# A change to a kernel

A Trainium2 kernel in Tile. Each change is traced through the code before it is run; then its result is given, and at the end why.

## The kernel

This version passes the check below. Parts that the changes do not touch are left out, as marked.

~~~python
from collections import deque
from contextlib import ExitStack
import concourse.bass as bass
import concourse.tile as tile
from concourse import mybir
from concourse.masks import make_identity
from concourse._compat import with_exitstack
F32 = mybir.dt.float32
F32R = mybir.dt.float32r
I32 = mybir.dt.int32
AF = mybir.ActivationFunctionType
ALU = mybir.AluOpType
AX = mybir.AxisListType
PSUM = bass.MemoryType.PSUM
P = 128
C = 128
EPS = 1e-5
BLK = 512
NT = BLK // P
IMG = 64
DI = 64
NST = 16
DH = 32
NH = 4
NE = 8
ATT_SCALE = 1.0 / (128.0**0.5)
SCORE_MAX = 50.0
VALUE_MAX = 1e12
@with_exitstack
def conv_mamba_attn_moe_kernel(ctx: ExitStack, tc: tile.TileContext, t: dict):
    nc = tc.nc
    x, out = t["x"], t["out"]
    B, _, L = x.shape
    NB = L // BLK
    NTILE = L // P
    ROWS = BLK // IMG
    const = ctx.enter_context(tc.tile_pool(name="const", bufs=1))
    small = ctx.enter_context(tc.tile_pool(name="small", bufs=4))
    dram = ctx.enter_context(tc.tile_pool(name="dram", bufs=2, space=bass.MemoryType.DRAM))
    tsave = dram.tile([B, P, NTILE * C], F32, name="tsave", bufs=1)
    setup = ExitStack()
    scratch = setup.enter_context(tc.tile_pool(name="scratch", bufs=1))
    def load(name, shape=None, src=None, eng=nc.sync, pool=const):
        src = t[name] if src is None else src
        w = pool.tile(list(shape or src.shape), F32, name=f"w_{name}")
        eng.dma_start(out=w, in_=src)
        return w
    ident = const.tile([P, P], F32, name="ident")
    make_identity(nc, ident)
    ones = const.tile([1, P], F32, name="ones")
    nc.gpsimd.memset(ones, 1.0)
    mhalf = const.tile([P, NT], F32, name="mhalf")
    nc.gpsimd.memset(mhalf, -0.5)
    rev = const.tile([P, NE], F32, name="rev")
# ... lines 55 to 69 left out
    taps = const.tile([P, 9, P], F32, name="taps")
    for k in range(9):
        nc.vector.tensor_scalar_mul(taps[:, k, :], ident, fc1w[:, k : k + 1])
    inxc = const.tile([P, 2, P], F32, name="inxc")
# ... lines 74 to 76 left out
    amat = const.tile([P, NST], F32, name="amat")
    nc.scalar.activation(amat, alog, AF.Exp)
    nc.vector.tensor_scalar_mul(amat, amat, -1.0)
    wdt = const.tile([P, P], F32, name="wdt")
    crow = const.tile([P, C], F32, name="crow")
    general = const.tile([1, 1], I32, name="general")
    with (
        tc.tile_pool(name="bound", bufs=1) as bd,
        tc.tile_pool(name="ps_w", bufs=2, space=PSUM) as ps_w,
    ):
        pw = ps_w.tile([P, P], F32, name="pw")
        nc.tensor.matmul(pw, lhsT=xdt, rhs=dtT, start=True, stop=True)
        nc.vector.tensor_copy(wdt, pw)
        pw = ps_w.tile([P, P], F32, name="pw")
        nc.tensor.matmul(pw[0:1, :], lhsT=bvc, rhs=wp, start=True, stop=True)
        crow1 = bd.tile([1, C], F32, name="crow1")
        nc.vector.tensor_add(crow1, pw[0:1, :], bp)
        pw = ps_w.tile([P, P], F32, name="pw")
        nc.tensor.matmul(pw, lhsT=ones, rhs=crow1, start=True, stop=True)
        nc.vector.tensor_copy(crow, pw)
        sq = bd.tile([P, 2 * NH + 1], F32, name="sq")
        nc.vector.memset(sq, 0.0)
        bsq = bd.tile([DH, 2 * NH], F32, name="bsq")
        for i, (w, bias) in enumerate(((wqn, bqn), (wkn, bkn))):
            for h in range(NH):
                r = slice(DH * h, DH * h + DH)
                pw = ps_w.tile([P, P], F32, name="pw")
                nc.tensor.matmul(pw[0:DH, 0:DH], lhsT=w[:, r], rhs=w[:, r], start=True, stop=True)
                g = bd.tile([DH, DH], F32, name="g", bufs=2)
                nc.vector.tensor_copy(g, pw[0:DH, 0:DH])
                pw = ps_w.tile([P, P], F32, name="pw")
# ... lines 108 to 114 left out
        g = bd.tile([P, C], F32, name="gv")
        nc.vector.tensor_mul(g, wv, wv)
        nc.vector.tensor_reduce(sq[:, 2 * NH : 2 * NH + 1], g, AX.X, ALU.add)
        col1 = bd.tile([P, 1], F32, name="col1")
        nc.vector.memset(col1, 1.0)
        pw = ps_w.tile([P, P], F32, name="pw")
        nc.tensor.matmul(pw[0:1, 0 : 2 * NH + 1], lhsT=col1, rhs=sq, start=True, stop=True)
        norm = bd.tile([1, 2 * NH + 1], F32, name="norm")
        nc.vector.tensor_copy(norm, pw[0:1, 0 : 2 * NH + 1])
        pw = ps_w.tile([P, P], F32, name="pw")
        nc.tensor.matmul(pw[0:1, 0 : 2 * NH], lhsT=col1[0:DH, :], rhs=bsq, start=True, stop=True)
        bnorm = bd.tile([1, 2 * NH], F32, name="bnorm")
        nc.vector.tensor_copy(bnorm, pw[0:1, 0 : 2 * NH])
        power = bd.tile([1, 4 * NH], F32, name="power")
        nc.gpsimd.memset(power[:, 0 : 2 * NH], 0.125)
        nc.gpsimd.memset(power[:, 2 * NH :], 0.5)
        wn = bd.tile([1, 2 * NH], F32, name="wn")
        nc.gpsimd.tensor_tensor(wn, norm[:, 0 : 2 * NH], power[:, 0 : 2 * NH], ALU.pow)
        nc.gpsimd.tensor_tensor(bnorm, bnorm, power[:, 2 * NH :], ALU.pow)
        most = bd.tile([1, 2 * NH], F32, name="most")
        nc.vector.scalar_tensor_tensor(most, wn, 1.001 * float(C) ** 0.5, bnorm, ALU.mult, ALU.add)
        score = bd.tile([1, NH], F32, name="score")
        nc.vector.tensor_mul(score, most[:, 0:NH], most[:, NH:])
        fine = bd.tile([1, NH + 1], F32, name="fine")
# ... lines 139 to 142 left out
        ok = bd.tile([1, 1], F32, name="ok")
        nc.vector.tensor_reduce(ok, fine, AX.X, ALU.min)
        nc.vector.tensor_scalar(ok, ok, -1.0, 1.0, ALU.mult, ALU.add)
        nc.vector.tensor_copy(general, ok)
    setup.close()
    def any_scores(whole, tok):
        wq, wk, bq, bk, bv, bp = (load(k, pool=whole) for k in ("wq", "wk", "bq", "bk", "bv", "bp"))
        def normalised(src, psum):
            st = small.tile([P, NT, 6], F32, name="st")
            mv = small.tile([P, NT, 2], F32, name="mv")
# ... lines 153 to 156 left out
            rs = small.tile([P, NT], F32, name="rs")
            nc.gpsimd.tensor_scalar_add(rs, mv[:, :, 1], EPS)
            nc.gpsimd.tensor_tensor(rs, rs, mhalf, ALU.pow)
            xt = tok.tile([P, NT, C], F32, name="xt")
# ... lines 161 to 165 left out
        def transposed(src, psum):
            ps = psum.tile([P, BLK], F32, tag="work", name="ps_t")
            for j in range(NT):
                nc.tensor.transpose(ps[:, j * P : (j + 1) * P], src[:, j, :], ident)
            return ps
        def summed(ps, terms):
            for i, (lhsT, rhs) in enumerate(terms):
                nc.tensor.matmul(ps, lhsT=lhsT, rhs=rhs, start=i == 0, stop=i == len(terms) - 1)
        def experts(o, t_tok, xf, lg):
            if True:
                with (
                    tc.tile_pool(name="moe", bufs=2) as moe,
                    tc.tile_pool(name="ps_ex", bufs=2, space=PSUM) as ps_ex,
                    tc.tile_pool(name="ps_moe", bufs=2, space=PSUM) as psum,
                ):
                    wide = [P, NTILE, NE]
                    def routed(name, last=NE):
                        return moe.tile([P, NTILE, last], F32, name=name, bufs=1)
# ... lines 184 to 192 left out
                    def largest(src, tag):
                        top, f, pick = routed(f"top{tag}", 1), routed(f"f{tag}", 1), routed(f"pick{tag}")
                        nc.vector.tensor_reduce(top, src, AX.X, ALU.max)
                        nc.vector.tensor_tensor(pick, src, top.to_broadcast(wide), ALU.is_equal)
                        nc.vector.tensor_mul(pick, pick, revb)
                        nc.vector.tensor_reduce(f, pick, AX.X, ALU.max)
                        nc.vector.tensor_tensor(pick, pick, f.to_broadcast(wide), ALU.is_equal)
                        return top, pick
# ... lines 201 to 210 left out
                    for i in range(NB):
                        for j in range(NT):
                            k = NT * i + j
                            ex = ps_ex.tile([P, NE, C], F32, name="ex")
# ... lines 215 to 226 left out
                        ps = psum.tile([P, BLK], F32, tag="work", name="ps_p")
# ... lines 228 to 231 left out
                        prT = moe.tile([NE, BLK], F32, name="prT")
                        nc.scalar.copy(prT, ps[0:NE, :])
                        ps = psum.tile([P, BLK], F32, tag="work", name="ps_f")
                        nc.tensor.matmul(ps, lhsT=eb8, rhs=prT, start=True, stop=False)
# ... lines 236 to 240 left out
                        res = moe.tile([P, BLK], F32, name="res")
                        nc.scalar.copy(res, ps)
                        nc.sync.dma_start(out=o[:, i * BLK : (i + 1) * BLK], in_=res)
        def layer1_any(o, t_tok, xa):
            with ExitStack() as es:
                att = es.enter_context(tc.tile_pool(name="att", bufs=1))
                qT = [att.tile([P, L], F32, name=f"qT{hp}") for hp in range(2)]
                kT = [att.tile([P, L], F32, name=f"kT{hp}") for hp in range(2)]
                v = att.tile([P, NTILE, NH, 2 * DH], F32, name="v")
                nc.gpsimd.memset(v[:, :, :, DH:], 1.0)
                lg = att.tile([P, NTILE, NE], F32, name="lg")
                with tc.tile_pool(name="ps_qkv", bufs=4, space=PSUM) as psum:
                    for i in range(NB):
                        s = slice(i * BLK, (i + 1) * BLK)
                        for hp in range(2):
                            for dst, w, bias in ((qT, wq, bq), (kT, wk, bk)):
                                ps = psum.tile([P, BLK], F32, tag="work", name="ps_qk")
# ... lines 258 to 261 left out
                        ps = psum.tile([P, NT, NH, DH], F32, tag="work", name="ps_v")
# ... lines 263 to 268 left out
                xf = whole.tile([P, L], F32, tag="xcm", name="xf")
                with (
                    tc.tile_pool(name="sm", bufs=2) as sm,
                    tc.tile_pool(name="ps_sc", bufs=3, space=PSUM) as ps_sc,
                    tc.tile_pool(name="ps_av", bufs=1, space=PSUM) as ps_av,
                    tc.tile_pool(name="ps_att", bufs=1, space=PSUM) as psum,
                ):
                    def row_max(qb):
                        mx = sm.tile([P, NH, NT, NB], F32, name="mx")
                        for hp in range(2):
                            for j in range(NT):
                                k = NT * qb + j
                                for kb in range(NB):
                                    sc = ps_sc.tile([P, 2, BLK], F32, tag="sc", name="sc1")
# ... lines 283 to 293 left out
                        neg = sm.tile([P, NH, NT], F32, name="neg")
                        nc.vector.tensor_reduce(neg, mx, AX.X, ALU.max, negate=True)
                        for h in range(NH):
                            r = 64 * (h % 2) + DH
                            ps = psum.tile([P, BLK], F32, tag="work", name="ps_m")
# ... lines 299 to 306 left out
                    def attended(qb, sums):
                        s = slice(qb * BLK, (qb + 1) * BLK)
                        for hp in range(2):
                            av = ps_av.tile([P, BLK], F32, name="av")
                            for k in range(NTILE):
                                sc = ps_sc.tile([P, 2, BLK], F32, tag="sc", name="sc2")
# ... lines 313 to 318 left out
                                pT = sm.tile([P, 2, BLK], F32, name="pT")
# ... lines 320 to 326 left out
                            avs = sm.tile([P, BLK], F32, name=f"avs{hp}")
                            nc.scalar.copy(avs, av)
                            sums.append(avs)
                    def closed(qb, sums):
                        ao = tok.tile([P, NT, NH, DH], F32, name="ao", bufs=1)
                        for j in range(NT):
                            ps = psum.tile([P, NH, 2 * DH], F32, tag="work", name="ps_a")
# ... lines 334 to 338 left out
                            rden = small.tile([P, NH, 1], F32, name="rden")
# ... lines 340 to 343 left out
                        aT = sm.tile([P, BLK], F32, name="aT", bufs=1)
                        nc.scalar.copy(aT, transposed(ao.rearrange("p j h d -> p j (h d)"), psum))
                        ps = psum.tile([P, NT, C], F32, tag="work", name="ps_o")
                        for j in range(NT):
                            summed(ps[:, j, :], [(aT[:, j * P : (j + 1) * P], wp), (ones, bp)])
                        tt = t_tok[:, NT * qb : NT * (qb + 1), :]
                        nc.vector.tensor_add(tt, ps, tt)
                        nc.scalar.copy(xf[:, qb * BLK : (qb + 1) * BLK], normalised(tt, psum))
                        ps = psum.tile([P, NT, NE], F32, tag="work", name="ps_r")
                        for j in range(NT):
# ... lines 354 to 362 left out
                    for _ in row_max(0):
                        pass
                    for qb in range(NB):
                        ahead = row_max(qb + 1) if qb + 1 < NB else iter(())
                        sums = []
                        for _ in attended(qb, sums):
                            next(ahead, None)
                        for _ in ahead:
                            pass
                        closed(qb, sums)
# ... lines 373 to 375 left out
    def queued(ins):
        e = ins.ins.engine
        if e in last:
            tc.add_manual_dep(
                ins.ins, last[e],
                mybir.DependencyInfo(mybir.DependencyClass.NoSync, mybir.DependencyReason.DATA),
                reason="order",
            )
        last[e] = ins.ins.name
        return ins
    class Queue:
        def __init__(self, engine):
            self.engine = engine
        def __getattr__(self, name):
            op = getattr(self.engine, name)
            return lambda *args, **kw: queued(op(*args, **kw))
# ... lines 392 to 394 left out
    def mm(out, lhsT, rhs, start=True, stop=True):
        tensor.matmul(out, lhsT=lhsT, rhs=rhs, start=start, stop=stop)
    def summed(ps, terms):
        for i, (lhsT, rhs) in enumerate(terms):
            mm(ps, lhsT, rhs, i == 0, i == len(terms) - 1)
    outgoing = []
    def send(out, in_, slots=1):
        outgoing.append([slots, out, in_])
    def flush():
        for entry in outgoing:
            entry[0] -= 1
            if entry[0] == 0:
                sync.dma_start(out=entry[1], in_=entry[2])
        outgoing[:] = [entry for entry in outgoing if entry[0]]
    main = ExitStack()
    def pool(name, bufs=1, space=None):
        return main.enter_context(
            tc.tile_pool(name=name, bufs=bufs, **({} if space is None else {"space": space}))
        )
# ... lines 414 to 416 left out
    def work(lane, shape=None):
        return ps_work.tile(shape or [P, BLK], F32, tag=f"work{lane}", name=f"ps_{lane}")
    def tmp(lane, name, shape=None):
        return side.tile(shape or [P, BLK], F32, tag=f"tmp{lane}", name=name, bufs=4)
    def transposed(lane, src):
        ps = work(lane)
        for j in range(NT):
            tensor.transpose(ps[:, j * P : (j + 1) * P], src[:, j, :], ident)
        return ps
    def by_tile(src):
        return src.rearrange("p (j c) -> p j c", c=P)
    def normalised(lane, src):
        st = small.tile([P, NT, 6], F32, name=f"st{lane}")
        mv = small.tile([P, NT, 2], F32, name=f"mv{lane}")
# ... lines 431 to 434 left out
        rs = small.tile([P, NT], F32, name=f"rs{lane}")
        vector.tensor_scalar_add(rs, mv[:, :, 1], EPS)
        shift = small.tile([P, NT], F32, name=f"shift{lane}")
# ... lines 438 to 452 left out
    IMAGE = "p (r w) -> p r w"
    def load_x(src, i, name):
        xs = side.tile([P, BLK], F32, tag="xs", name=name, bufs=4)
        sync.dma_start(out=xs, in_=src[:, i * BLK : (i + 1) * BLK])
        return xs
    def group_norm(b):
        gst = small.tile([P, NB, 6], F32, name="gst", bufs=1)
        ahead = [load_x(x[b], i, "xg") for i in range(2)]
        yield
        yield
        for i in range(0, NB, 2):
            now = ahead
            if i + 2 < NB:
                ahead = [load_x(x[b], i + 2 + u, "xg") for u in range(2)]
            yield
            for u in range(2):
                vector.bn_stats(out=gst[:, i + u, :], in_=now[u])
            yield
        gmv = small.tile([P, 2], F32, name="gmv", bufs=1)
# ... lines 472 to 475 left out
        gm = small.tile([P, 1], F32, name="gm", bufs=2)
        vector.tensor_copy(gm, ps[:, 0:1])
        gd = small.tile([P, 1], F32, name="gd", bufs=1)
        vector.tensor_sub(gd, gmv[:, 0:1], gm)
        gv = small.tile([P, 1], F32, name="gv", bufs=1)
# ... lines 481 to 485 left out
        gr = small.tile([P, 1], F32, name="gr", bufs=2)
# ... lines 487 to 490 left out
    def first_norm(b, i, lane):
# ... lines 492 to 503 left out
        y0 = mix.tile([P, ROWS + 2, IMG + 2], F32, name="y0", bufs=4)
# ... lines 505 to 508 left out
        if i == 0:
            gpsimd.memset(y0[:, 0, inner], 0.0)
        else:
            above = y0_of[b, i - 1]
            scalar.activation(
                above[:, ROWS + 1, inner], ps[:, 0, :], AF.Identity, bias=lnb, scale=lnw
            )
            gpsimd.tensor_copy(y0[:, 0, inner], above[:, ROWS, inner])
        if i == NB - 1:
            gpsimd.memset(y0[:, ROWS + 1, inner], 0.0)
        y0_of[b, i] = y0
        yield
    def y0_rows(b, i, dr=1, dc=1):
        return y0_of[b, i][:, dr : dr + ROWS, dc : dc + IMG]
    def conv(b, i):
        cm = tmp("Y", "cm")
        h = work("Y") if b == 0 else cm
        hr = h.rearrange(IMAGE, w=IMG)
        def tap(k):
            y0 = y0_rows(b, i, k // 3, k % 3)
            w = fc1w[:, k : k + 1]
            if b == 0:
                mm(hr, taps[:, k, :], y0, k == 0, k == 8)
            elif k == 0:
                vector.tensor_scalar(hr, y0, w, fc1b, ALU.mult, ALU.add)
            else:
                vector.scalar_tensor_tensor(hr, y0, w, hr, ALU.mult, ALU.add)
        for k in range(0, 9, 2):
# ... lines 537 to 568 left out
        xn = mix.tile([P, 3 + BLK], F32, name="xn", bufs=3)
        scalar.activation(xn[:, 3:], ps, AF.Identity, bias=lnb, scale=lnw)
        if i == 0:
            gpsimd.memset(xn[:, 0:3], 0.0)
        else:
            gpsimd.tensor_copy(xn[:, 0:3], xn_of[b, i - 1][:, BLK : BLK + 3])
        xn_of[b, i] = xn
        pairs = mix.tile([P, 2, 2 + BLK], F32, name="pairs")
# ... lines 577 to 586 left out
    def inputs(b, i, p):
# ... lines 588 to 598 left out
        xin = mix.tile([P, BLK], F32, name="xin", bufs=2)
        scalar.activation(xin, ps, AF.Silu, bias=cb)
        zs = mix.tile([P, BLK], F32, name="zs", bufs=4)
# ... lines 602 to 609 left out
        bc = tmp("Y", "bc")[0:DI, :]
        scalar.copy(bc, pb[0:DI, :])
        bcd = dram.tile([2, NST, 2 * BLK], F32, name="bcd", bufs=4)
        send(bcd.rearrange("c n (k q) -> (c n k) q", k=2), bc)
# ... lines 614 to 618 left out
        delta = mix.tile([P, BLK], F32, name="delta", bufs=2)
# ... lines 620 to 622 left out
        du = mix.tile([P, BLK], F32, name="du", bufs=2)
# ... lines 624 to 632 left out
    states = [mix.tile([P, 2, NST], F32, name=f"state{k}") for k in range(2)]
    def fetched(b, i, p, n):
        bcd = in_of[b, i, p][4]
        w = mix.tile([P, 2, BLK], F32, name="rows", bufs=4)
        sync.dma_start(
            out=w.rearrange("p k q -> p (k q)"),
            in_=bcd[:, n, :][None].to_broadcast([DI, 2, 2 * BLK]),
        )
        return w
    def decayed(b, i, p, n):
        da = mix.tile([P, BLK], F32, name="da", bufs=3)
        scalar.activation(da, in_of[b, i, p][2], AF.Exp, scale=amat[:, n : n + 1])
        return da
    def driven(b, i, p, n, w):
        du = in_of[b, i, p][3]
        h = mix.tile([P, BLK], F32, name="h", bufs=3)
        vector.tensor_mul(h, w[:, 0, :], du)
        return h
    def scan(b, i, p, n, w, da, h):
        vector.tensor_tensor_scan(
            out=h, data0=da, data1=h, initial=0.0 if i == 0 else states[b % 2][:, p, n : n + 1],
            op0=ALU.mult, op1=ALU.add,
        )
        hc = mix.tile([P, BLK], F32, name="hc", bufs=5)
        vector.tensor_mul(hc, w[:, 1, :], h)
        return hc
    def scanned(b, i, p, y):
        xin, zs, delta, du, bcd = in_of.pop((b, i, p))
        vector.scalar_tensor_tensor(xin, xin, dsk, y, ALU.mult, ALU.add)
        gpsimd.tensor_mul(zs, xin, zs)
        gated[b, i, p] = zs
    def turned_on(y, term, first, last):
        for j in range(NT):
            s = slice(j * P, (j + 1) * P)
            tensor.matmul(
                y[:, s], lhsT=term[:, s], rhs=ident, start=first and j == 0,
                stop=last and j == NT - 1, is_transpose=True,
            )
    def summed_up(b, i, p, y):
        scanned(b, i, p, y)
        done.add(("scan", b, i, p))
        if p == 1:
            lanes["X"].appendleft((("closed", b, i), closed(b, i), []))
    def turned_back(b, i, p, yT):
        y = ps_y.tile([P, BLK], F32, name="y")
        for j in range(NT):
            tensor.transpose(y[:, j * P : (j + 1) * P], yT[:, j * P : (j + 1) * P], ident)
        summed_up(b, i, p, y)
    vst = side.tile([P, NH, NT, 2 * DH], F32, name="vst")
    gpsimd.memset(vst[:, :, :, DH:], 1.0)
    def closed(b, i):
        if i == 0:
            kqv[b] = [], [], [], dram.tile([P, NTILE * C], F32, name="td", bufs=3)
        kd, qd, vd, td = kqv[b]
        j, u = divmod(i, 2)
        if u == 0:
            kd.append(dram.tile([P, 2, 2 * BLK], F32, name=f"kd{j}"))
            qd.append(dram.tile([P, 2, 2, 2 * BLK], F32, name=f"qd{j}"))
            vd.append(dram.tile([NH, 2, P, NT * 2 * DH], F32, name=f"vd{j}"))
# ... lines 692 to 727 left out
        tt = side.tile([P, NT, C], F32, name="tt")
# ... lines 729 to 736 left out
        xa = tmp("X", "xa")
        scalar.copy(xa, ps)
        yield
        for d, w, bias in ((kd, wkn, bkn), (qd, wqn, bqn)):
# ... lines 741 to 743 left out
            hi = side.tile([P, BLK], F32R, name="hi", bufs=2)
            vector.tensor_scalar(hi, ps, bias, None, ALU.add)
            lo = side.tile([P, BLK], F32R, name="lo", bufs=2)
# ... lines 747 to 749 left out
            for half, w in enumerate((hi, lo)):
                w = w.bitcast(F32)
                if len(d.shape) == 4:
                    send(d[:, :, half, sj], w[:, None, :].to_broadcast([P, 2, BLK]))
                else:
                    send(d[:, half, sj], w)
            yield
# ... lines 757 to 763 left out
    STEP = 2
    def queries(b, qp, h):
        qs = att.tile([P, 2 * BLK], F32R, name="qs", bufs=2)
        src = kqv[b][1][qp][DH * h : DH * h + DH].rearrange("d a r l -> (d a r) l")
        sync.dma_start(out=qs.bitcast(F32), in_=src)
        return qs
    def keys(b, h, k, u, n):
        ks = att.tile([P, 2 * BLK], F32R, name="ks", bufs=3)
        src = kqv[b][0][k][DH * h : DH * h + DH].rearrange("d a l -> (d a) l")
        src = src[:, u * BLK : (u + n) * BLK]
        sync.dma_start(
            out=ks[:, : n * BLK].bitcast(F32),
            in_=src[:, None, :].to_broadcast([2 * DH, 2, n * BLK]),
        )
        return ks
    def values(b, h, k, u, n):
        v = att.tile([P, 2, NT, 2 * DH], F32, name="v", bufs=3)
        sync.dma_start(
            out=v[:, :n].rearrange("p i j d -> p i (j d)"),
            in_=kqv[b][2][k][h, u : u + n].rearrange("i p q -> p i q"),
        )
        return v
    RUNS = (
# ... lines 787 to 789 left out
    def ready(b, part):
        last = max(2 * part[0] + 1, 2 * part[2] + part[3] + part[4] - 1)
        return all(("closed", b, i) in done for i in range(last + 1))
    def attention(b):
        seen, parts = {}, []
        for q, lo, hi in RUNS:
# ... lines 796 to 798 left out
            for h in range(NH):
                for k0, k1 in zip(cuts, cuts[1:]):
                    parts.append((
                        q, h, k0 // 2, k0 % 2, k1 - k0, k0 == lo, k1 == hi, known > 0,
                        seen[q] == NB,
                    ))
        assert all(n == NB for n in seen.values())
        def load(part, qs=None):
            q, h, k, u, n = part[:5]
            if qs is None:
                qs = queries(b, q, h)
            return qs, keys(b, h, k, u, n), values(b, h, k, u, n)
        prev = None
        ahead = None
        for at, part in enumerate(parts):
            q, h, k, _, n, first, last, more, final = part
            if ahead is None:
                while not ready(b, part):
                    yield None
                ahead = load(part)
                for _ in range(2):
                    yield None
            qs, ks, v = ahead
            ahead = None
            for g in range(0, NT * n, STEP):
                if g == 0 and last:
                    prev = None
                    if more:
                        prev = att.tile([P, BLK], F32, name="prev", bufs=2)
                        sync.dma_start(out=prev, in_=partial.pop((b, q, h)))
                if g >= NT * n - 3 * STEP and ahead is None and at + 1 < len(parts):
                    nxt = parts[at + 1]
                    if ready(b, nxt):
                        ahead = load(nxt, qs if nxt[:2] == (q, h) and not nxt[5] else None)
                pTs = []
                for j in range(g, g + STEP):
                    sc = ps_sc.tile([P, 2, BLK], F32, name="sc")
# ... lines 836 to 840 left out
                    pT = att.tile([P, 2, BLK], F32, name="pT", bufs=4)
                    scalar.activation(pT, sc, AF.Exp, scale=ATT_SCALE)
                    pTs.append((v[:, j // NT, j % NT, :], pT))
                yield (
                    b, q, h, pTs, first and g == 0, last and g + STEP == NT * n, prev, final,
                )
    sums, partial, total, inverse, later = [None], {}, {}, {}, deque()
    def weighted(group):
        b, q, h, pTs, first, last, prev, final = group
        if first:
            sums[0] = ps_av.tile([P, BLK], F32, name="av")
        av = sums[0]
        for k, (v, pT) in enumerate(pTs):
            for u in range(2):
                mm(
                    av[64 * u : 64 * u + 2 * DH, :], v, pT[:, u, :],
                    first and k == 0, last and k == STEP - 1,
                )
        if last:
            avs = att.tile([P, BLK], F32, name="avs", bufs=2)
            scalar.copy(avs, av)
            if prev is not None:
                gpsimd.tensor_add(avs, avs, prev)
            if not final:
                partial[b, q, h] = dram.tile([P, BLK], F32, name=f"avd{q}{h}")
                send(partial[b, q, h], avs, 3)
                return
            if h == 0:
                total[b, q] = dram.tile([2, 2, NH, DH, BLK], F32, name=f"total{q}")
            d = total[b, q]
            send(d[:, :, h].rearrange("u k r q -> (u k) r q"), avs, 3)
            if h == NH - 1:
                work_left = inverted(b, q)
                later.extend((slot + n, work_left) for n in (4, 6, 8))
    def inverted(b, q):
        den = small.tile([P, 2 * NH * BLK // P], F32, name="den", bufs=1)
        n = den.shape[1]
        for u in range(2):
            sync.dma_start(
                out=den[DI * u : DI * u + DI, :],
                in_=total[b, q][u, 1, :, 0].rearrange("h (a n) -> h a n", n=n),
            )
        yield
        vector.reciprocal(den, den)
        inverse[b, q] = d = dram.tile([2, NH, BLK], F32, name="inverse", bufs=4)
        send(d.rearrange("u h (a n) -> (u h a) n", n=n), den)
        yield
        for u in range(2):
            lanes["X"].append((
                ("out", b, 2 * q + u), lambda lane, i=2 * q + u: finished(b, i, lane), [],
            ))
        yield
    def finished(b, qb, lane):
        q, u = divmod(qb, 2)
        td = kqv[b][3]
        s = slice(qb * BLK, (qb + 1) * BLK)
        acc = side.tile([P, NT, C], F32, name="acc", bufs=2)
        aT, inv = tmp(lane, "aT"), tmp(lane, "inv")
        sync.dma_start(out=aT, in_=total[b, q][u, 0].rearrange("h d q -> (h d) q"))
        sync.dma_start(
            out=inv, in_=inverse[b, q][u][:, None, :].to_broadcast([NH, DH, BLK])
        )
        sync.dma_start(out=acc.rearrange("p j c -> p (j c)"), in_=td[:, s])
        yield
        yield
        yield
        vector.tensor_mul(aT, aT, inv)
        yield
        ps = work(lane, [P, NT, C])
        for j in range(NT):
            mm(ps[:, j, :], aT[:, j * P : (j + 1) * P], wp)
        yield
        vector.tensor_add(acc, ps, acc)
        xt = yield from normalised(lane, acc)
        ps = transposed(lane, xt)
        yield
        xf = tmp(lane, "xf")
        scalar.copy(xf, ps)
        yield
        ps = work(lane, [P, NT, NE])
        for j in range(NT):
            mm(ps[:, j, :], xf[:, j * P : (j + 1) * P], rw)
        wide = [P, NT, NE]
        def routed(name, n=NE):
            return small.tile([P, NT, n], F32, name=f"{name}{lane}", bufs=1)
        yield
        pr = routed("pr")
        vector.tensor_add(pr, ps, rb[:, None, :].to_broadcast(wide))
        m = routed("m", 1)
        vector.tensor_reduce(m, pr, AX.X, ALU.max)
        vector.tensor_sub(pr, pr, m.to_broadcast(wide))
        yield
        yield
        scalar.activation(pr, pr, AF.Exp)
        yield
        yield
        revb = rev[:, None, :].to_broadcast(wide)
        def largest(src, tag):
            top, f, pick = routed(f"top{tag}", 1), routed(f"f{tag}", 1), routed(f"pick{tag}")
            vector.tensor_reduce(top, src, AX.X, ALU.max)
            vector.tensor_tensor(pick, src, top.to_broadcast(wide), ALU.is_equal)
            vector.tensor_mul(pick, pick, revb)
            vector.tensor_reduce(f, pick, AX.X, ALU.max)
            vector.tensor_tensor(pick, pick, f.to_broadcast(wide), ALU.is_equal)
            return top, pick
        top1, pick1 = largest(pr, 1)
        rest = routed("rest")
        vector.scalar_tensor_tensor(rest, pick1, -2.0, pr, ALU.mult, ALU.add)
        top2, pick2 = largest(rest, 2)
        vector.tensor_add(pick1, pick1, pick2)
        vector.tensor_mul(pr, pr, pick1)
        vector.tensor_add(top1, top1, top2)
        vector.reciprocal(top1, top1)
        vector.tensor_mul(pr, pr, top1.to_broadcast(wide))
        yield
        ps = work(lane)
        for j in range(NT):
            tensor.transpose(ps[0:NE, j * P : (j + 1) * P], pr[:, j, :], ident)
        yield
        prT = tmp(lane, "prT")[0:NE, :]
        scalar.copy(prT, ps[0:NE, :])
        shares = dram.tile([NE, BLK], F32, name=f"shares{lane}")
        send(shares, prT)
        yield
        def share(e):
            if lane == "X":
                w = side.tile([P, 2, BLK], F32, name="share", bufs=3)
            else:
                w = mix.tile([P, 2, BLK], F32, tag="rows", name="share", bufs=4)
            sync.dma_start(
                out=w.rearrange("p k q -> p (k q)"),
                in_=shares[e : e + 2].rearrange("e q -> (e q)")[None].to_broadcast([P, 2 * BLK]),
            )
            return w
        ps = work(lane)
        mm(ps, eb8, prT, True, False)
        for j in range(NT):
            mm(ps[:, j * P : (j + 1) * P], acc[:, j, :], ident, False, j == NT - 1)
        yield
        res = tmp(lane, "res")
        scalar.copy(res, ps)
        yield
        ahead = deque(share(e) for e in (0, 2))
        yield
        yield
        for e in range(0, NE, 2):
            if e + 4 < NE:
                ahead.append(share(e + 4))
            yield
            w = ahead.popleft()
            if e:
                vector.tensor_add(res, res, ps)
            vector.tensor_mul(w, w, xf[:, None, :].to_broadcast([P, 2, BLK]))
            yield
            ps = work(lane)
            for u in range(2):
                mm(ps, ew[:, e + u, :], w[:, u, :], u == 0, u == 1)
        yield
        vector.tensor_add(res, res, ps)
        send(out[b][:, s], res, 2)
        yield
    lanes, done, running = {"X": deque(), "Y": deque()}, set(), {}
    inside = {"X": False, "Y": False}
    def advance(lane, second):
        if inside[lane] != second:
            return False
        while True:
            if lane not in running:
                tasks = lanes[lane] if lanes[lane] or slot < len(units) else lanes["X"]
                if not tasks or not all(k in done for k in tasks[0][2]):
                    return False
                if (
                    tasks[0][0][0] == "out" and slot < len(units) + 4
                    and not 2 <= slot % (2 * NST) < NST + 2
                ):
                    return False
                key, stages, _ = tasks.popleft()
                running[lane] = key, stages(lane) if callable(stages) else stages
            key, stages = running[lane]
            try:
                next(stages)
                inside[lane] = not second
                return True
            except StopIteration:
                assert not second
                done.add(key)
                del running[lane]
    def until(key):
        while key not in done:
            flush()
            count = len(done)
            moved = [
                advance(*half) for half in (("X", True), ("Y", False), ("Y", True), ("X", False))
            ]
            assert any(moved) or len(done) > count, key
    blocks = [(b, i) for b in range(B) for i in range(NB)]
    def before(k, n):
        return [("freed", *blocks[k - n])] if k >= n else []
    X, Y = lanes["X"], lanes["Y"]
    def upper(k):
        b, i = blocks[k]
        if i == 0:
            Y.append((("group", b), group_norm(b), []))
        if k != 1:
            Y.append((("y0", b, i), first_norm(b, i, "Y"), before(k, 4)))
    X.append((("y0", *blocks[1]), first_norm(*blocks[1], "X"), [("y0", *blocks[0])]))
    for k in range(-2, len(blocks)):
        if 0 <= k:
            b, i = blocks[k]
            Y.append((("in", b, i, 1), inputs(b, i, 1), [("scan", *blocks[k - 1], 1)] if k else []))
        if k + 2 < len(blocks):
            b, i = blocks[k + 2]
            if k + 2 == 0 or i > 0:
                upper(k + 2)
        if 0 <= k + 1 < len(blocks):
            b, i = blocks[k + 1]
            below = [("y0", b, i + 1)] if i < NB - 1 else []
            Y.append((("xn", b, i), conv(b, i), before(k + 1, 3) + below))
            Y.append((
                ("in", b, i, 0), inputs(b, i, 0),
                before(k + 1, 2) + ([("scan", *blocks[k], 0)] if k >= 0 else []),
            ))
        if 0 < k + 2 < len(blocks) and blocks[k + 2][1] == 0:
            upper(k + 2)
    left = [None]
    def attention_groups():
        for b in range(B):
            yield from attention(b)
        left.clear()
    groups = attention_groups()
    units = [(b, i, p, n) for b, i in blocks for p in range(2) for n in range(NST)]
    ALONE = NB // 2 * 2 * NST
    rows, decays, old, due, closing = {}, {}, None, deque(), deque()
    y_of, waiting, slot = {}, None, 0
    while slot < len(units) or due or closing or waiting or left or later or lanes["X"] or running:
        flush()
        for ahead in range(slot if slot == 0 else slot + 3, min(slot + 4, len(units))):
            until(("in", *units[ahead][:3]))
            rows[ahead] = fetched(*units[ahead])
        if old:
            (b, i, p, n), h = old
            if i < NB - 1:
                scalar.copy(states[b % 2][:, p, n : n + 1], h[:, BLK - 1 : BLK])
            old = None
        for ahead in range(slot if slot == 0 else slot + 2, min(slot + 3, len(units))):
            decays[ahead] = decayed(*units[ahead])
        unit = units[slot] if slot < len(units) else None
        if unit:
            w = rows.pop(slot)
            h = driven(*unit, w)
        advance("X", True)
        group = next(groups, None)
        if unit:
            hc = scan(*unit, w, decays.pop(slot), h)
            old = unit, h
            late = slot >= ALONE and unit[3] == 0
            due.append((slot + 1 + late, unit, hc, unit[3] == 0))
        advance("Y", False)
        while closing and closing[0][0] <= slot:
            turned_back(*closing.popleft()[1:])
        while due and due[0][0] <= slot:
            at, unit, term, first = due.popleft()
            b, i, p, n = unit
            if first:
                y_of[b, i, p] = ps_y.tile([P, BLK], F32, name="y")
            y, ends = y_of[b, i, p], n == NST - 1
            if at <= ALONE:
                mm(y, ident, term, first, ends)
                if ends:
                    summed_up(b, i, p, y_of.pop((b, i, p)))
            else:
                turned_on(y, term, first, ends)
                if ends:
                    yT = mix.tile([P, BLK], F32, name="yT")
                    scalar.copy(yT, y_of.pop((b, i, p)))
                    closing.append((slot + 1, b, i, p, yT))
        advance("Y", True)
        if waiting:
            weighted(waiting)
        waiting = group
        advance("X", False)
        while later and later[0][0] <= slot:
            next(later.popleft()[1])
        slot += 1
    while outgoing:
        flush()
    main.close()
    with tc.If(nc.values_load(general[0:1, 0:1]) > 0):
        again = ExitStack()
        whole = again.enter_context(tc.tile_pool(name="whole", bufs=1))
        tok = again.enter_context(tc.tile_pool(name="tok", bufs=2))
        layer1_any, anew = any_scores(whole, tok)
        with tc.For_i(0, B, 1) as b:
            t_tok = whole.tile([P, NTILE, C], F32, name="t_tok")
            xa = whole.tile([P, L], F32, tag="xcm", name="xa")
            nc.sync.dma_start(
                out=t_tok.rearrange("p k c -> p (k c)"),
                in_=tsave[bass.ds(b, 1)].rearrange("o p q -> (o p) q"),
            )
            with tc.tile_pool(name="ps_again", bufs=4, space=PSUM) as psum:
                for i in range(NB):
                    ps = anew(t_tok[:, NT * i : NT * (i + 1), :], psum)
                    nc.scalar.copy(xa[:, i * BLK : (i + 1) * BLK], ps)
            layer1_any(out[bass.ds(b, 1)].rearrange("o p q -> (o p) q"), t_tok, xa)
        again.close()
def _laid_out(i):
    import numpy as np
    f = {k: np.asarray(a) for k, a in i.items()}
    c0 = {k[len("L0_conv_") :]: a for k, a in f.items() if k.startswith("L0_conv_")}
    def col(a):
        return a.reshape(-1, 1)
    def row(a):
        return a.reshape(1, -1)
    def twice(a):
        return np.repeat(a, 2, axis=0)
    z = np.zeros((P, P), np.float32)
    inx, inz = z.copy(), z.copy()
    wout = np.zeros((P, 2, P), np.float32)
    wbc = np.zeros((P, 2, NST, 2), np.float32)
    xdt, dtT = np.zeros((4, P), np.float32), np.zeros((4, P), np.float32)
    for c in range(2):
        d = slice(c, P, 2)
        for p in range(2):
            s = slice(64 * p + 32 * c, 64 * p + 32 * c + 32)
            inx[s, d] = c0["in_proj_w"][:DI].T
            inz[s, d] = c0["in_proj_w"][DI:].T
            wout[d, p, s] = c0["out_proj_w"].T
        wbc[d, c] = c0["x_proj_w"][2:].reshape(2, NST, DI).transpose(2, 1, 0)
        xdt[2 * c : 2 * c + 2, d] = c0["x_proj_w"][:2]
        dtT[2 * c : 2 * c + 2, d] = c0["dt_proj_w"].T
    w = f["L1_attn_W_qkv"].reshape(C, NH, DH, 3)
    bw = f["L1_attn_b_qkv"].reshape(NH, DH, 3)
    wq, wk = np.zeros((C, 2, P), np.float32), np.zeros((C, 2, P), np.float32)
    bq, bk = np.zeros((P, 2), np.float32), np.zeros((P, 2), np.float32)
    for h in range(NH):
        s = slice(64 * (h % 2), 64 * (h % 2) + DH)
        wq[:, h // 2, s], wk[:, h // 2, s] = w[:, h, :, 0], w[:, h, :, 1]
        bq[s, h // 2], bk[s, h // 2] = bw[h, :, 0], bw[h, :, 1]
        bk[64 * (h % 2) + DH, h // 2] = 1.0
    x = f["x"]
    laid = {
        "x": x.reshape(x.shape[0], C, -1),
        "xtok": x.reshape(x.shape[0], C, -1, P).transpose(0, 3, 2, 1).reshape(x.shape[0], P, -1),
        "gmat": np.kron(np.eye(C // 4), np.full((4, 4), 0.25)).astype(np.float32),
        "lnw": col(c0["ln_w"]), "lnb": col(c0["ln_b"]),
        "lcw": col(c0["lc_ln_w"]), "lcb": col(c0["lc_ln_b"]),
        "fc1w": c0["lc_fc1_w"].reshape(C, 9), "fc1b": col(c0["lc_fc1_b"]),
        "fc2T": c0["lc_fc2_w"].T, "fc2b": col(c0["lc_fc2_b"]),
        "inx": inx, "inz": inz,
        "cw": twice(c0["conv1d_w"]).T,
        "cb": col(twice(c0["conv1d_b"])),
        "xdt": xdt, "dtT": dtT, "dtb": col(twice(c0["dt_proj_b"])),
        "wbc": wbc.reshape(P, -1), "alog": twice(c0["A_log"]),
        "dsk": col(twice(c0["D_skip"])), "wout": wout,
        "projT": c0["proj_w"].T, "projb": row(c0["proj_b"]), "skip": c0["skip_scale"],
        "wq": wq, "wk": wk, "wv": w[:, :, :, 2].reshape(C, C),
        "bq": bq, "bk": bk, "bv": row(bw[:, :, 2]),
        "wqn": w[:, :, :, 0].reshape(C, C), "wkn": w[:, :, :, 1].reshape(C, C),
        "bqn": col(bw[:, :, 0]), "bkn": col(bw[:, :, 1]), "bvc": col(bw[:, :, 2]),
        "wp": f["L1_attn_W_proj"], "bp": row(f["L1_attn_b_proj"]),
        "rw": f["L1_ffn_router_w"], "rb": f["L1_ffn_router_b"],
        "ew": f["L1_ffn_expert_w"].transpose(1, 0, 2), "eb8": f["L1_ffn_expert_b"],
    }
    return {k: np.ascontiguousarray(a) for k, a in laid.items()}
def kernel(**inputs):
    import concourse.bacc as bacc
    from concourse.bass_utils import run_bass_kernel_spmd
    laid = _laid_out(inputs)
    nc = bacc.Bacc("TRN2", target_bir_lowering=False, num_devices=1)
    t = {
        k: nc.dram_tensor(f"in_{k}", a.shape, mybir.dt.from_np(a.dtype), kind="ExternalInput").ap()
        for k, a in laid.items()
    }
    t["out"] = nc.dram_tensor("out", laid["x"].shape, F32, kind="ExternalOutput").ap()
    with tile.TileContext(nc) as tc:
        conv_mamba_attn_moe_kernel(tc, t)
    r = run_bass_kernel_spmd(nc, [{f"in_{k}": a for k, a in laid.items()}], core_ids=[0])
    return r.results[0]["out"].reshape(inputs["x"].shape)
~~~

## The check

Each version is built for the chip and then run in the instruction-level simulator with its race detector on. The run must end, and the outputs must be finite and agree with the reference within bounds. A version can fail by a data race, a semaphore race, a deadlock, NaN or inf, wrong values, a read of memory that it has not written, or a refusal by the build. The simulator fills memory that was never written with NaN and refuses most reads of bytes that still belong to an earlier tile. Tile gives a tile its slot at its first write; tiles of one tag take their slots in the order in which the code first writes them, while other ready work may be reordered; a deadlock over slots is found when the kernel is built.

## Change 1, to the kernel above

~~~diff
--- before.py
+++ after.py
@@ -1070,29 +1070,23 @@
     groups = attention_groups()
     units = [(b, i, p, n) for b, i in blocks for p in range(2) for n in range(NST)]
     ALONE = NB // 2 * 2 * NST
-    rows, decays, old, due, closing = {}, {}, None, deque(), deque()
+    rows, decays, due, closing = {}, {}, deque(), deque()
     y_of, waiting, slot = {}, None, 0
     while slot < len(units) or due or closing or waiting or left or later or lanes["X"] or running:
         flush()
         for ahead in range(slot if slot == 0 else slot + 3, min(slot + 4, len(units))):
             until(("in", *units[ahead][:3]))
             rows[ahead] = fetched(*units[ahead])
-        if old:
-            (b, i, p, n), h = old
-            if i < NB - 1:
-                scalar.copy(states[b % 2][:, p, n : n + 1], h[:, BLK - 1 : BLK])
-            old = None
-        for ahead in range(slot if slot == 0 else slot + 2, min(slot + 3, len(units))):
-            decays[ahead] = decayed(*units[ahead])
         unit = units[slot] if slot < len(units) else None
         if unit:
             w = rows.pop(slot)
             h = driven(*unit, w)
         advance("X", True)
         group = next(groups, None)
+        for ahead in range(slot if slot == 0 else slot + 2, min(slot + 3, len(units))):
+            decays[ahead] = decayed(*units[ahead])
         if unit:
             hc = scan(*unit, w, decays.pop(slot), h)
-            old = unit, h
             late = slot >= ALONE and unit[3] == 0
             due.append((slot + 1 + late, unit, hc, unit[3] == 0))
         advance("Y", False)
@@ -1115,6 +1109,9 @@
                     scalar.copy(yT, y_of.pop((b, i, p)))
                     closing.append((slot + 1, b, i, p, yT))
         advance("Y", True)
+        if unit and unit[1] < NB - 1:
+            b, i, p, n = unit
+            scalar.copy(states[b % 2][:, p, n : n + 1], h[:, BLK - 1 : BLK])
         if waiting:
             weighted(waiting)
         waiting = group
~~~

### Trace

1. The diff, in order.
 - `old` leaves the initialiser line.
 - The state copy at the head of a slot, guarded by `if old:`, is removed. It wrote `states[b % 2]` from the previous slot's `h` under the names saved with it.
 - The `decayed` loop moves below `group = next(groups, None)`. It touches tag `da` (3 bufs) and reads `delta` and `amat`.
 - `old = unit, h` goes.
 - A new state copy follows `advance("Y", True)`. It uses `unit`, `h` and `states`. No tile, pool or shape is new.

2. The `decayed` move. Slot 0 writes da for units 0, 1, 2; slot 1 writes unit 3; slot s writes s+2. Does unit 3 take a buffer still wanted? Its buffer is unit 0's, whose last reader is the scan issued in slot 0. `decays.pop(slot)` finds its key: slot 0 fills 0 to 2 just above the scan, and later slots were filled two slots before. In the last two slots the range is empty.

3. Does `delta` survive until the moved read? `in_of.pop` runs in `scanned`, after the block's last term is due, and all of that block's decays are issued by then. An `inputs` task is queued behind `("scan", ...)` of the preceding block and same p. `advance("X", True)` now precedes the decay, but only lane X's tasks run there. Closed.

4. Engine order for the new copy. ScalarE takes it after the scan of the same slot. That scan waits on a da issued earlier on ScalarE, so no cycle forms. The operands are an SBUF [128,1] source and destination, legal for ScalarE. `h` has 3 bufs, and its next reuse is three slots later.

5. Which value does `unit` hold at the new copy? It is set by `unit = units[slot] if slot < len(units) else None`, but the loop between contains `at, unit, term, first = due.popleft()`, which rebinds it. `h` is not rebound there.
 - Slot 0: due holds (1, unit 0). The test `due[0][0] <= slot` is false, so unit 0 pairs with h of unit 0. Correct.
 - Slot 1: due holds (1, unit 0), (2, unit 1). Unit 0 is popped, and `unit` is now unit 0. The copy writes column n=0 from h of unit 1.
 - Slot 2: column n=1 receives h of unit 2.
 - Slot 16: column p=0, n=15 receives h of p=1, n=0.
 So early states are already those of the neighbouring unit. They are finite but wrong.

6. Does each column still get some write before its read? Below `ALONE`, column k is written at slot k+1 and read one block (32 slots) later, so yes.
 From `ALONE = NB // 2 * 2 * NST` on, `late = slot >= ALONE and unit[3] == 0` delays n=0 by one slot. Let s be such a slot.
 - Slot s appends (s+2, unit s) and pops unit s-1. The copy goes to unit s-1's column.
 - Slot s+1 appends (s+2, unit s+1). The head is s+2, so nothing is popped and `unit` stays s+1.
 - Slot s+2 pops units s and s+1 in turn. `unit` ends as s+1.
 Unit s, with n=0, is never the value of `unit` at the copy, so its column is not written.

7. Consequence per image. For b=0 the n=0 columns were written in the first blocks and then stay stale. For b=1 every slot is at least 32·NB, above `ALONE`, so all n=0 units are late. `states[1][:, 0, 0:1]` and `states[1][:, 1, 0:1]` have no writer anywhere. Other columns are written, so the tile exists with those two columns empty.
 At b=1, i=1, p=0, n=0, `initial=0.0 if i == 0 else states[b % 2][:, p, n : n + 1]` reads an empty column. No printed line clears `states`: `states = [mix.tile([P, 2, NST], ...)]` only names the tiles.

8. Is there a b=1? B comes from `x.shape`, and the input sizes are not printed. Two state tiles chosen by `b % 2` and the `if b == 0` branch in `conv` are code for at least two images. With B=1 only wrong values would remain: those of step 5 and the stale n=0 columns of step 7.

9. Tail slots. Past `len(units)`, `unit` starts as None; a due pop may set it to a unit with i = NB-1, which the guard skips. No fault there.

10. Weighing. Two faults share the rebinding of `unit`. The shifted states are certain, but show only when outputs are compared. The read of a never written `states[1]` column comes during the run, and is met before that comparison. What it reads is either the simulator's NaN fill or an earlier tile's bytes, so NaN is the near alternative name. The forecast is a read of unwritten memory, on every schedule with two images.

Verdict before the run: it reads memory that it has not written, or goes out of bounds (chance of passing: 2 in 100).

### Result

The version read memory that it had not written, or went out of bounds.

~~~text
RuntimeError: Attempt to read data for sbuf tensor state1_331 (id: 73) accessed memory that's potentially conflicting with
  - w_inx_141 (line 45, id: 38)
~~~

## Trying a fix

Steps 5 to 7 found this: the due loop rebinds `unit`, so late n=0 columns of `states[1]` get no writer. `state1_331` is that tile; `w_inx_141` is the earlier tile whose bytes, never overwritten there, the scan's `initial` reads. The copy needs the slot's own unit.

~~~diff
--- before.py
+++ after.py
@@ -1094,6 +1094,5 @@
             turned_back(*closing.popleft()[1:])
         while due and due[0][0] <= slot:
-            at, unit, term, first = due.popleft()
-            b, i, p, n = unit
+            at, (b, i, p, n), term, first = due.popleft()
             if first:
                 y_of[b, i, p] = ps_y.tile([P, BLK], F32, name="y")
~~~

The due loop no longer touches `unit`, so each copy pairs the slot's unit with its own `h`. Every column, the late n=0 ones included, is written 32 slots before its next scan reads it, and tail slots keep None. No tile or byte is added. `h` is read in its own slot, inside its three buffers. The remaining risk is an ordering trouble from the moved ScalarE work that the first fault hid; the printed order shows no cycle. Chance of passing: 94 in 100.

The patched version passed the check.

The pass confirms that keeping `unit` whole through the due loop lets every image's state columns be written and the outputs agree; the patched version was not run on a chip. The patch cures the fault. It adds no wait and gives up no part of the change: `old` stays removed and the `decayed` loop stays moved. Saving the slot's unit under another name before the loop would serve as well.

## Why change 1 failed

The deciding rule, that most reads of bytes still belonging to an earlier tile are refused, is the check's; the missing write is the code's. Before the change, `old = unit, h` saved both names ahead of the due loop, and the next slot unpacked them, so the loop could rebind `unit` without harm.

The shifted states of step 5 break a second rule: a saved state has to go to the column of the unit whose scan made it. The comparison with the reference would judge that.

By the code a chip would be harmed: the scan would start from leftover bytes (not run).

The trace in hindsight. The forecast was right. Steps 5 to 7 decided it and hold.

The result settles two doubts. Step 8 could not see B; a read of `state1_331` means that a second image was processed. Step 10 left open NaN fill or an earlier tile's bytes; the message shows the latter.

The second fault, the shifted states of step 5 (slot 1 writing unit 0's column from unit 1's `h`), is gone in the patched version, because the same repaired line removes it.

To carry over. When a write is moved to later in a loop body and its indices are taken from a live name instead of a saved one, look for every rebinding of that name in between, and run the trips where a delayed queue changes which value remains.
